# A change to a kernel

A Trainium2 kernel in raw Bass. Each change is traced through the code before it is run; then its result is given, and at the end why.

## The inputs

From the reference program:

~~~python
kernel_name = 'mk_seq_preln_d1_jaxref_r8_ea6a46'
_drawn_inputs = setup_inputs
def setup_inputs(seed: int=0):
    np.random.seed(seed)
    _w = jnp.asarray
    def _L0_attn_setup():
        import jax, jax.numpy as jnp
        import numpy as np
        NQ, NKV, HD, SW = (32, 8, 64, 64)
        QM = NQ // NKV
        def _rope_tables(L):
            inv_freq = (1.0 / 1024.0) ** jnp.linspace(0.0, 1.0, HD // 4)
            inv_freq = jnp.concatenate([inv_freq, jnp.zeros(HD // 4)])
            theta = jnp.arange(L, dtype=jnp.float32)[:, None] * inv_freq[None, :]
            return (jnp.cos(theta), jnp.sin(theta))
        def _apply_rope(x, cos, sin):
            x1, x2 = jnp.split(x, 2, axis=-1)
            return jnp.concatenate([x1 * cos + x2 * sin, -x1 * sin + x2 * cos], axis=-1)
        key = jax.random.key(seed)
        k1, k2, k3 = jax.random.split(key, 3)
        B, L, D = (1, 256, 256)
        x = jax.random.normal(k1, (B, L, D), jnp.float32)
        W_qkv = jax.random.normal(k2, (D, (NQ + 2 * NKV) * HD), jnp.float32) * 0.02
        W_out = jax.random.normal(k3, (NQ * HD, D), jnp.float32) * 0.02
        s = jnp.zeros((1, NKV, QM), jnp.float32)
        return {'x': x, 'W_qkv': W_qkv, 'W_out': W_out, 's': s}
    _L0_attn_in = _L0_attn_setup()
    def _L0_ffn_setup():
        import math
        import jax, jax.numpy as jnp
        import numpy as np
        NUM_EXPERTS = 8
        TOP_K = 2
        CAP_FACTOR = 1.25
        D_MODEL = 256
        D_HIDDEN = 1024
        B, S = (4, 256)
        key = jax.random.key(seed)
        ks = jax.random.split(key, 6)
        x = jax.random.normal(ks[0], (B, S, D_MODEL), dtype=jnp.float32)
        gating_w = jax.random.normal(ks[1], (D_MODEL, NUM_EXPERTS), dtype=jnp.float32) * (1.0 / math.sqrt(D_MODEL))
        w1 = jax.random.normal(ks[2], (NUM_EXPERTS, D_MODEL, D_HIDDEN), dtype=jnp.float32) * (1.0 / math.sqrt(D_MODEL))
        b1 = jnp.zeros((NUM_EXPERTS, D_HIDDEN), dtype=jnp.float32)
        w2 = jax.random.normal(ks[3], (NUM_EXPERTS, D_HIDDEN, D_MODEL), dtype=jnp.float32) * (1.0 / math.sqrt(D_HIDDEN))
        b2 = jnp.zeros((NUM_EXPERTS, D_MODEL), dtype=jnp.float32)
        return {'x': x, 'gating_w': gating_w, 'w1': w1, 'b1': b1, 'w2': w2, 'b2': b2}
    _L0_ffn_in = _L0_ffn_setup()
    _d = {'L0_attn_x': _L0_attn_in['x'], 'L0_attn_W_qkv': _L0_attn_in['W_qkv'], 'L0_attn_W_out': _L0_attn_in['W_out'], 'L0_attn_s': _L0_attn_in['s'], 'L0_ffn_gating_w': _L0_ffn_in['gating_w'], 'L0_ffn_w1': _L0_ffn_in['w1'], 'L0_ffn_b1': _L0_ffn_in['b1'], 'L0_ffn_w2': _L0_ffn_in['w2'], 'L0_ffn_b2': _L0_ffn_in['b2']}
    _x0 = _d['L0_attn_x']
    _d['L0_attn_x'] = jax.random.normal(jax.random.fold_in(jax.random.key(seed), 1), (4, 512, 256), dtype=_x0.dtype)
    del _x0
    return _d
def setup_inputs(seed=0):
    import zlib
    import numpy as np
    out = dict(_drawn_inputs(seed))
    spreads = {'L0_attn_s': (0.0, 0.1), 'L0_ffn_b1': (0.0, 0.1), 'L0_ffn_b2': (0.0, 0.1)}
    factors = {}
    for name, (base, spread) in spreads.items():
        noise = np.random.default_rng([zlib.crc32(name.encode()), seed]).standard_normal(out[name].shape)
        drawn = base * np.exp(spread * noise) if base else spread * noise
        out[name] = jnp.asarray(drawn.astype(out[name].dtype))
    for name, factor in factors.items():
        out[name] = (out[name] * factor).astype(out[name].dtype)
    return out
~~~

## The kernel

This version passes the check below. Parts that the changes do not touch are left out, as marked.

~~~python
from contextlib import ExitStack
import concourse.bass as bass
from concourse import mybir
from concourse.alu_op_type import AluOpType as ALU
F32 = mybir.dt.float32
F32R = mybir.dt.float32r
U32 = mybir.dt.uint32
ACT = mybir.ActivationFunctionType
AX = mybir.AxisListType.X
P = 128
B, L, D = 4, 512, 256
T = B * L
TILES = T // P
TPB = L // P
KC = D // P
NKV, QM, HD = 8, 4, 64
NQ = NKV * QM
GROUPS = B * NKV
BAND = 64
GW = QM * HD + 2 * HD
# ... lines 21 to 23 left out
E, HID, CAP, TOPK = 8, 1024, 640, 2
HC = HID // P
SLOTT = CAP // P
HALF = CAP // 2
EPS = 1e-5
# ... lines 29 to 35 stand in the diff
BLOCKS = L // BLK
# ... lines 37 to 47 stand in the diff
            return c.enter_context(nc.sbuf_tensor(name, shape, dt))
        banks = [ctx.enter_context(nc.psum_tensor(f"bank{i}", [P, 512], F32)) for i in range(8)]
        FFN2 = banks[3:8]
        PV, SCORE, PROJ, QKT = banks[0:4], banks[4:7], banks[7], banks[7]
        SCORE_OF = [(1, 2), (0, 1), (2, 0), (1, 2), (0, 1), (2, 0), (1, 2), (1, 0)]
        LN_TILES = TILES - TPB
        x_sb = sb("x_sb", [P, TILES, D])
        identity = sb("identity", [P, P])
        stats = sb("stats", [P, LN_TILES, 6])
        mean_var = sb("mean_var", [P, LN_TILES, 2])
        var_eps = sb("var_eps", [P, LN_TILES])
        std = sb("std", [P, LN_TILES])
        rstd0 = sb("rstd0", [P, LN_TILES])
# ... lines 61 to 67 stand in the diff
        iota8 = sb("iota8", [P, E])
        logit_max = sb("logit_max", [P, TPB])
        gates = sb("gates", [P, TPB, E])
        gate_sum = sb("gate_sum", [P, TPB])
        top_val = sb("top_val", [P, TPB, 8])
# ... lines 73 to 79 stand in the diff
        prefix = sb("prefix", [P, TPB, E])
        picked = sb("picked", [P, TPB, TOPK, E])
        position = sb("position", [P, TPB, TOPK])
        valid = sb("valid", [P, TPB, TOPK])
# ... lines 84 to 91 stand in the diff
        s_w_hi = sem("s_w_hi")
        s_w_lo = sem("s_w_lo")
# ... lines 94 to 105 left out
        s_sink = sem("s_sink")
        s_denom = sem("s_denom")
# ... lines 108 to 114 stand in the diff
        s_norm_turned = sem("s_norm_turned")
        s_xT_hi = sem("s_xT_hi")
# ... lines 117 to 134 left out
        s_residual = sem("s_residual")
        s_zero_rows = sem("s_zero_rows")
# ... lines 137 to 145 left out
        s_scattered = sem("s_scattered")
        s_w1_in = sem("s_w1_in")
        s_w2_in = sem("s_w2_in")
        s_b1_turned = sem("s_b1_turned")
        s_b1 = sem("s_b1")
        s_w1_hi = sem("s_w1_hi")
# ... lines 152 to 158 stand in the diff
        s_hidden = sem("s_hidden")
        s_relu = sem("s_relu")
        s_hidden_hi = sem("s_hidden_hi")
# ... lines 162 to 172 stand in the diff
        w_lo = [sb(f"w_lo{i}", [P, KC, GW], F32R, c=actx) for i in range(2)]
        wo_sb = sb("wo_sb", [P, NKV * 2, D], c=actx)
        xcur = sb("xcur", [P, 2, KC, L], F32R, c=actx)
        MASK_W = 2 * L - P
# ... lines 177 to 200 left out
        mctx = ExitStack()
        w1_raw = sb("w1_raw", [P, KC, HID], c=mctx)
        w2_raw = sb("w2_raw", [P, HC, D], c=mctx)
        b1_rows = sb("b1_rows", [E * HC, P], c=mctx)
        b1_sb = sb("b1_sb", [P, E, HC], c=mctx)
        b1_cur = sb("b1_cur", [P, HC], c=mctx)
        b2_sb = sb("b2_sb", [P, E, D], c=mctx)
        w1_hi = sb("w1_hi", [P, KC, HID], F32R, c=mctx)
# ... lines 209 to 223 stand in the diff
            "dve": [s_heads, s_residual],
        }
        def start_ahead(eng, name):
            for s in AHEAD[name]:
                eng.sem_inc(s, 1)
        def later(n):
# ... lines 230 to 235 stand in the diff
        PV_AT, at = {}, 0
        for n, blocks in [(18, 3), (20, 4), (22, 4), (24, 5)]:
# ... lines 238 to 265 left out
        LOGITS_AT = 16 + 15
        SHIFT_AT = 32
# ... lines 268 to 273 stand in the diff
            b, t = divmod(n, TPB)
            if b == 0:
                return xcur[:, part, :, t * P:(t + 1) * P]
            return (probs_t[1][:, (b - 1) * TPB:b * TPB, :]
                    [:, part * KC:(part + 1) * KC, t * P:(t + 1) * P].bitcast(F32R))
        NORM_BANKS = banks[0:4]
# ... lines 280 to 283 left out
        def _(sp):
            sp.dma_start(x_sb[:, 0:TPB, :], x_rows[:, 0:TPB, :]).then_inc(s_x_in[0], 16)
            QW, KW = NQ * HD, NKV * HD
            w_rows = w_qkv.rearrange("(c p) n -> p c n", p=P)
            def load_w(g, j):
# ... lines 289 to 291 left out
                sp.dma_start(w_raw[j][:, :, 0:QM * HD],
                             w_rows[:, :, bass.ds(k * (QM * HD), QM * HD)]).then_inc(s_w_in[j], 16)
                sp.dma_start(w_raw[j][:, :, QM * HD:QM * HD + HD],
                             w_rows[:, :, bass.ds(k * HD + QW, HD)]).then_inc(s_w_in[j], 16)
                sp.dma_start(w_raw[j][:, :, QM * HD + HD:GW],
                             w_rows[:, :, bass.ds(k * HD + (QW + KW), HD)]).then_inc(s_w_in[j], 16)
# ... lines 298 to 307 left out
            def spread_recip(g):
# ... lines 309 to 313 left out
                for p in range(PAIRS):
                    sp.dma_start(recip_wide[p * HD:(p + 1) * HD, :, :].rearrange("p a (c i) -> p a c i", i=BLK),
                                 recip_rows.rearrange("(x a c) i -> x a c i", x=1, a=QUADS)[:, :, p * 8:p * 8 + 8, :]
                                 .broadcast_to([HD, QUADS, 8, BLK])).then_inc(s_recip_in, 16)
# ... lines 318 to 333 left out
            for b in range(1, B):
# ... lines 335 to 337 left out
                             ).then_inc(s_parts_out, 16)
                if b == 1:
# ... lines 340 to 347 stand in the diff
                if g + 3 < GROUPS:
                    load_w(g + 3, (g + 3) % 2)
                spread_v(g + 1, (g + 1) % 2, (g + 1) // 2)
                b, last_of_batch = divmod(g + 2, NKV)
# ... lines 352 to 399 stand in the diff
            def own(ins):
                steps[0] += 1
                ins.then_inc(s_pool, 1)
                pool.wait_ge(s_pool, steps[0])
# ... lines 404 to 410 stand in the diff
                    pool.wait_ge(s_proj, (g - 1) * TPB)
                nc.gpsimd.tensor_copy(w_hi[j][:, :, :], w_raw[j][:, :, :]).then_inc(s_w_hi, 1)
# ... lines 413 to 417 left out
            for a in range(QUADS):
                rows = mask[a * BLK:(a + 1) * BLK, :].rearrange("p (t c j) -> p t c j", c=QUADS, j=BLK)
                own(nc.gpsimd.affine_select(out=rows, in_=rows, compare_op=ALU.is_ge, fill=0.0,
                                            base=P * a + (TPB - 1) * BLK,
                                            pattern=[[-BLK, 2 * TPB - 1], [-P, QUADS], [-1, BLK]], channel_multiplier=1))
                own(nc.gpsimd.affine_select(out=rows, in_=rows, compare_op=ALU.is_ge, fill=0.0,
                                            base=BAND - 1 - (P * a + (TPB - 1) * BLK),
                                            pattern=[[BLK, 2 * TPB - 1], [P, QUADS], [1, BLK]], channel_multiplier=-1))
            pool.sem_inc(s_const, 1)
            before_group = steps[0]
            ROT_STEPS = 4
            def rotate(g, t):
# ... lines 430 to 439 left out
                base = before_group + q * ROT_STEPS
                nc.gpsimd.tensor_tensor(a, rot, cos.broadcast_to([P, NH, 2, RH]), ALU.mult).then_inc(s_pool, 1)
                nc.gpsimd.tensor_tensor(c[:, :, 0, :], rot[:, :, 1, :], sin.broadcast_to([P, NH, RH]),
                                        ALU.mult).then_inc(s_pool, 1)
                nc.gpsimd.tensor_tensor(c[:, :, 1, :], rot[:, :, 0, :], nsin.broadcast_to([P, NH, RH]),
                                        ALU.mult).then_inc(s_pool, 1)
                pool.wait_ge(s_pool, base + 3)
                nc.gpsimd.tensor_tensor(rot, a, c, ALU.add).then_inc(s_pool, 1)
                pool.wait_ge(s_pool, base + 4)
                nc.gpsimd.tensor_copy(src[:, NH * HD:GW], src[:, QM * HD:NH * HD]).then_inc(s_rot, 1)
            pool.wait_ge(s_small_in, 16)
            def pool_step(n, g, j):
                if n in ROT_AT:
                    t = ROT_AT[n]
                    rotate(g, t)
# ... lines 455 to 465 stand in the diff
            for t in range(TPB):
                rotate(0, t)
# ... lines 468 to 470 left out
            nc.gpsimd.iota(iota8[:, :], pattern=[[1, E]], base=0, channel_multiplier=0,
                           allow_small_or_imprecise_dtypes=True)
            nc.gpsimd.memset(before[:, :], 1.0).then_inc(s_pool2, 1)
            pool.wait_ge(s_pool2, 1)
# ... lines 475 to 498 stand in the diff
                act.wait_ge(s_var, n + 1)
                nc.scalar.activation(std[:, 0:(TPB, LN_TILES)[n]], var_eps[:, 0:(TPB, LN_TILES)[n]],
                                     ACT.Sqrt).then_inc(s_std, 1)
            def norm_hi(n):
                act.wait_ge(s_norm_turned, n + 1)
                nc.scalar.activation(xT_part(n, 0), NORM_BANKS[n % 4][:, 0:D].rearrange("p (c q) -> p c q", c=KC),
                                     ACT.Copy).then_inc(s_xT_hi, 1)
            def proj_out(g, t):
# ... lines 507 to 513 left out
                nc.scalar.activation(v_next[:, t, :], PROJ[:, GW - HD:GW], ACT.Copy).then_inc(s_proj_out, 1)
            def qk_out(g, j, t):
                act.wait_ge(s_qk_turned, g * TPB + t + 1)
                nc.scalar.activation(qk_blocks[j][:, :, :, t, :],
                                     QKT[:, 0:3 * P].rearrange("p (s c i) -> p s c i", s=3, i=BLK),
                                     ACT.Copy).then_inc(s_qk_ready, 1)
# ... lines 520 to 550 left out
            def act_route(r, b, last):
# ... lines 552 to 554 left out
                if r in X2T_AT:
                    half = X2T_AT[r]
                    act.wait_ge(s_norm2_turned, b + 1)
                    act.wait_ge(s_zero_rows, 16)
                    nc.scalar.activation(x2T[:, half * 4:half * 4 + 4, :],
                                         PV[2 + half][:, :].rearrange("p (c q) -> p c q", c=4),
                                         ACT.Copy).then_inc(s_x2T, 1)
                if r == SHIFT_AT + 1:
                    act.wait_ge(s_shifted, b + 1)
                    nc.scalar.activation(gates[:, :, :], gates[:, :, :], ACT.Exp).then_inc(s_gate_exp, 1)
            all_periods(act, act_step, act_route)
            act.wait_ge(s_residual, 2 * GROUPS + 1)
            act.wait_ge(s_b1_turned, 1)
            nc.scalar.activation(b1_sb[:, :, :], PV[3][:, 0:E * HC].rearrange("p (e c) -> p e c", e=E),
                                 ACT.Copy).then_inc(s_b1, 1)
            act.wait_ge(s_b1, 1)
            def w1_split(e):
                act.wait_ge(s_w1_in, e * 16 + 16)
                if later(e):
                    act.wait_ge(s_hidden, e * HC)
# ... lines 575 to 582 stand in the diff
                    act.wait_ge(s_expert, e * SLOTT)
                nc.scalar.activation(w2_hi[:, :, :], w2_raw[:, :, :], ACT.Copy).then_inc(s_w2_hi, 1)
            def slots_split(e):
                for c in range(3):
                    act.wait_ge(s_slots_turned, e * 3 + (c + 1))
                    n0, n1 = c * 512, min(KC * CAP, c * 512 + 512)
                    nc.scalar.activation(slots_hi[:, n0:n1], banks[c][:, 0:n1 - n0],
                                         ACT.Copy).then_inc(s_slots_hi, 1)
            def relus(e, with_w2):
                act.wait_ge(s_b1, e + 2)
                for c in range(HC):
                    n = e * HC + c
                    act.wait_ge(s_hidden, n + 1)
                    if later(n - 1):
                        act.wait_ge(s_hidden_lo, n - 1)
                    for half in range(2):
                        ins = nc.scalar.activation(hidden[c % 2][:, half * HALF:(half + 1) * HALF],
                                                   banks[4 + 2 * (c % 2) + half][:, 0:HALF], ACT.Relu,
                                                   bias=b1_cur[:, c:c + 1])
# ... lines 602 to 615 stand in the diff
            ln_steps, route_steps = [0], [0]
            def ln(ins):
                ln_steps[0] += 1
                ins.then_inc(s_ln, 1)
                dve.wait_ge(s_ln, ln_steps[0])
            def var_of(tiles):
                nc.vector.tensor_scalar(var_eps[:, 0:tiles], mean_var[:, 0:tiles, 1], EPS, None, ALU.add).then_inc(s_var, 1)
# ... lines 623 to 629 left out
            def layernorm(n, first, tiles):
                for t in range(tiles):
                    if t % TPB == 0:
                        dve.wait_ge(s_x_in[(first + t) // TPB], 16)
                    ln(nc.vector.bn_stats(stats[:, t, :], x_sb[:, first + t, :]))
                    ln(nc.vector.bn_aggr(mean_var[:, t, :], stats[:, t, :]))
                var_of(tiles)
                rstd_of(n, tiles)
# ... lines 638 to 644 stand in the diff
                nc.vector.tensor_tensor(xT_part(n, 1), NORM_BANKS[n % 4][:, 0:D].rearrange("p (c q) -> p c q", c=KC),
                                        xT_part(n, 0).bitcast(F32), ALU.subtract).then_inc(s_xT_lo, 1)
            def sinks(g, j):
                cols = sink_all[:, bass.ds((g % NKV) * QM, QM)]
                nc.vector.tensor_copy(sink_cur[:, j, :], cols).then_inc(s_sink, 1)
                nc.vector.tensor_scalar(sink_neg[:, j, :], cols, -1.0, None, ALU.mult).then_inc(s_sink, 1)
            def dve_step(n, g, j):
                if n == -1:
                    sinks(g, j)
                if 0 <= n < UNITS:
# ... lines 655 to 659 left out
                    nc.vector.tensor_tensor_reduce(
                        probs[n % RING][:, :], SCORE[SCORE_OF[n // 2][n % 2]][:, :], mask[:, L - P - t * P:2 * L - P - t * P], -SCALE,
                        sink_neg[:, j, h:h + 1], ALU.add, ALU.min, neg_max[j][:, n:n + 1]).then_inc(s_neg_max, 1)
                u = n - 3
                if 0 <= u < UNITS and u % 2 == 0:
                    h, t = head_tile(u)
                    dve.wait_ge(s_probs, g * UNITS + u + 2)
                    if u == 0 and g == 1:
                        dve.wait_ge(s_parts_out, 16 * (B - 1))
# ... lines 669 to 694 left out
                if n in HEADS_AT:
# ... lines 696 to 701 left out
                    for a in (2 * half, 2 * half + 1):
                        ins = nc.vector.tensor_tensor(
# ... lines 704 to 730 left out
            def dve_route(r, b, last):
                def step(ins):
                    route_steps[0] += 1
                    ins.then_inc(s_route, 1)
                    dve.wait_ge(s_route, route_steps[0])
                if r in STATS_AT:
                    t = STATS_AT[r]
                    dve.wait_ge(s_residual, b * (2 * NKV) + (2 * NKV + t // 2))
# ... lines 739 to 744 left out
                if r == NORM2_AT:
# ... lines 746 to 752 stand in the diff
                    logits = PV[2][:, 0:TPB * E].rearrange("p (t e) -> p t e", e=E)
                    step(nc.vector.tensor_reduce(logit_max[:, :], logits, AX, ALU.max))
                    nc.vector.tensor_tensor(gates[:, :, :], logits,
                                            logit_max[:, :].unsqueeze(2).broadcast_to([P, TPB, E]),
# ... lines 757 to 763 left out
                if r == TOP_AT:
                    for t in range(TPB):
                        nc.vector.max(top_val[:, t, :], gates[:, t, :]).then_inc(s_top, 1)
                if r == TOP_AT:
                    dve.wait_ge(s_top, b * (2 * TPB) + TPB)
                    for t in range(TPB):
                        nc.vector.max_index(top_idx[:, t, :], top_val[:, t, :], gates[:, t, :]).then_inc(s_top, 1)
                    dve.wait_ge(s_top, b * (2 * TPB) + 2 * TPB)
                    step(nc.vector.tensor_copy(top_e[:, :, :], top_idx[:, :, 0:TOPK]))
                if r == INDEX_AT:
                    for c in range(TOPK):
                        ins = nc.vector.tensor_tensor(onehot[:, :, c, :],
                                                      iota8[:, :].unsqueeze(1).broadcast_to([P, TPB, E]),
                                                      top_e[:, :, c].unsqueeze(2).broadcast_to([P, TPB, E]), ALU.is_equal)
                    step(ins)
                    nc.vector.tensor_tensor(count[:, :, :], onehot[:, :, 0, :], onehot[:, :, 1, :],
                                            ALU.add).then_inc(s_count, 1)
                if r == TOP_W_AT:
# ... lines 782 to 789 stand in the diff
                    sums_of = PV[3][:, 0:2 * TPB * E].rearrange("p (s t e) -> p s t e", s=2, e=E)
                    for t in range(TPB):
                        step(nc.vector.tensor_tensor(prefix[:, t, :], sums_of[:, 0, t, :], placed[:, :], ALU.add))
                        ins = nc.vector.tensor_tensor(placed[:, :], placed[:, :], sums_of[:, 1, t, :], ALU.add)
                        if t + 1 < TPB:
                            step(ins)
                    ins.then_inc(s_place, 1)
                if r == PLACE_AT:
                    step(nc.vector.tensor_tensor(picked[:, :, :, :], onehot[:, :, :, :],
                                                 prefix[:, :, :].unsqueeze(2).broadcast_to([P, TPB, TOPK, E]),
                                                 ALU.mult))
                    step(nc.vector.tensor_reduce(position[:, :, :], picked[:, :, :, :], AX, ALU.add))
                if r == SLOT_AT:
                    nc.vector.tensor_scalar(valid[:, :, :], position[:, :, :], float(CAP), None, ALU.is_lt)
# ... lines 804 to 816 stand in the diff
            all_periods(dve, dve_step, dve_route)
            def slots_split(e):
                for c in range(3):
                    n0, n1 = c * 512, min(KC * CAP, c * 512 + 512)
                    dve.wait_ge(s_slots_hi, e * 3 + (c + 1))
                    nc.vector.tensor_tensor(slots_lo[:, n0:n1], banks[c][:, 0:n1 - n0],
                                            slots_hi[:, n0:n1].bitcast(F32), ALU.subtract).then_inc(s_slots_lo, 1)
            def hidden_split(e):
                if later(e):
                    dve.wait_ge(s_expert, e * SLOTT)
                for c in range(HC):
                    n = e * HC + c
                    dve.wait_ge(s_relu, n + 1)
                    nc.vector.tensor_copy(hidden_hi[:, c, :], hidden[c % 2][:, :]).then_inc(s_hidden_hi, 1)
                    dve.wait_ge(s_hidden_hi, n + 1)
                    nc.vector.tensor_tensor(hidden_lo[:, c, :], hidden[c % 2][:, :],
# ... lines 833 to 871 stand in the diff
            pe.wait_ge(s_const, 2)
            def turn_norm(n):
# ... lines 874 to 876 left out
                for kc in range(KC):
                    ins = nc.tensor.transpose(NORM_BANKS[n % 4][:, kc * P:(kc + 1) * P],
                                              xn2[:, n % TPB, kc * P:(kc + 1) * P], identity[:, :])
                ins.then_inc(s_norm_turned, 1)
            def project(g, j, t):
                q = g * TPB + t
                if t == 0:
# ... lines 884 to 886 left out
                    else:
                        pe.wait_ge(s_xcur, (g // NKV) * 16)
# ... lines 889 to 892 left out
                for kc in range(KC):
                    for m, (part, w) in enumerate([(0, w_hi[j]), (0, w_lo[j]), (1, w_hi[j])]):
                        ins = nc.tensor.matmul(PROJ[:, 0:GW], xcur[:, part, kc, t * P:(t + 1) * P],
                                               w[:, kc, :], start=(kc == 0 and m == 0), stop=(kc == KC - 1 and m == 2))
                ins.then_inc(s_proj, 1)
            def turn_qk(g, t):
# ... lines 899 to 904 left out
                for s in range(PAIRS + 1):
                    ins = nc.tensor.transpose(QKT[:, s * P:(s + 1) * P], src[:, s * P:(s + 1) * P], identity[:, :])
                ins.then_inc(s_qk_turned, 1)
            def pe_step(n, g, j):
# ... lines 909 to 919 left out
                if n in PV_AT:
# ... lines 921 to 929 left out
                    for blk in PV_AT[n]:
                        c, d = divmod(blk, TPB)
                        for a in range(QUADS):
                            rows = slice(a * BLK, (a + 1) * BLK)
                            for p in range(PAIRS):
                                ins = nc.tensor.matmul(PV[a][p * HD:(p + 1) * HD, 0:2 * P],
# ... lines 936 to 942 left out
                if n in Y_AT:
                    half = Y_AT[n]
                    pe.wait_ge(s_heads, 2 * g + half + 1 + 1)
                    for a in (2 * half, 2 * half + 1):
                        for h in range(2):
                            ins = nc.tensor.matmul(
# ... lines 949 to 970 left out
            pe.wait_ge(s_xT_lo, B * TPB)
            pe.wait_ge(s_wo_in, 64)
            pe.wait_ge(s_gate_in, 16)
            pe.wait_ge(s_const, 4)
            def pe_route(r, b, last):
                if r == TURN2_AT:
                    pe.wait_ge(s_norm2, b * TPB + TPB)
                    pe.wait_ge(s_heads, 2 * (b * NKV + NKV if last else b * NKV + NKV + 1) + 1)
                    for t in range(TPB):
                        for kc in range(KC):
                            m = t * KC + kc
                            ins = nc.tensor.transpose(PV[2 + m // 4][:, (m % 4) * P:(m % 4 + 1) * P],
                                                      xn2[:, t, kc * P:(kc + 1) * P], identity[:, :])
                    ins.then_inc(s_norm2_turned, 1)
                if r == LOGITS_AT:
                    pe.wait_ge(s_x2T, b * 2 + 2)
                    for t in range(TPB):
                        for kc in range(KC):
                            ins = nc.tensor.matmul(PV[2][:, t * E:(t + 1) * E], x2T[:, t * KC + kc, :],
                                                   gate_sb[:, kc, :], start=(kc == 0), stop=(kc == KC - 1))
                    ins.then_inc(s_logits, 1)
                if r == COUNT_AT:
                    pe.wait_ge(s_count, b + 1)
                    pe.wait_ge(s_heads, 2 * (b * NKV + NKV if last else b * NKV + NKV + 2) + 1)
                    for s, w in enumerate((before, ones)):
                        ins = nc.tensor.matmul(PV[3][:, s * TPB * E:(s + 1) * TPB * E], w[:, :],
                                               count[:, :, :].rearrange("p t e -> p (t e)"), start=True, stop=True)
                    ins.then_inc(s_prefix, 1)
            all_periods(pe, pe_step, pe_route)
            pe.wait_ge(s_bias_in, 32)
# ... lines 1001 to 1014 stand in the diff
            W2X = [(hidden_hi, w2_hi), (hidden_hi, w2_lo), (hidden_lo, w2_hi)]
            def to_hidden(e):
                pe.wait_ge(s_slots_lo, e * 3 + 3)
                pe.wait_ge(s_w1_lo, e + 1)
                for c in range(HC):
                    n = e * HC + c
                    if c < 2 and later(e):
                        pe.wait_ge(s_expert_sb, e * SLOTT - (2 if c == 0 else 0))
                    if later(n - 1):
                        pe.wait_ge(s_relu, n - 1)
                    for half in range(2):
                        for kc in range(KC):
                            for m, (w, a) in enumerate(W1X):
                                at = kc * CAP + half * HALF
                                ins = nc.tensor.matmul(banks[4 + 2 * (c % 2) + half][:, 0:HALF],
                                                       w[:, kc, c * P:(c + 1) * P], a[:, at:at + HALF],
                                                       start=(kc == 0 and m == 0), stop=(kc == KC - 1 and m == 2))
                    ins.then_inc(s_hidden, 1)
            def to_rows(e):
                pe.wait_ge(s_w2_lo, e + 1)
                for s in range(SLOTT):
                    for c in range(HC):
                        if s == 0:
                            pe.wait_ge(s_hidden_lo, e * HC + (c + 1))
                        for m, (a, w) in enumerate(W2X):
                            ins = nc.tensor.matmul(FFN2[s][:, 0:D], a[:, c, s * P:(s + 1) * P], w[:, c, :],
                                                   start=(c == 0 and m == 0), stop=(c == HC - 1 and m == 2))
# ... lines 1042 to 1056 stand in the diff
    theta = np.arange(L, dtype=np.float32)[:, None] * freq[None, :]
    tables = np.stack([np.cos(theta), np.sin(theta), -np.sin(theta)], axis=1).astype(np.float32)
# ... lines 1059 to 1077 left out
~~~

## The check

Each version is built for the chip and then run in the instruction-level simulator with its race detector on. The run must end, and the outputs must be finite and agree with the reference within bounds. A version can fail by a data race, a semaphore race, a deadlock, NaN or inf, wrong values, a read of memory that it has not written, or a refusal by the build. The simulator fills memory that was never written with NaN and refuses most reads of bytes that still belong to an earlier tile. The race detector takes semaphore waits and drains, with what follows from them, as order. Queue order serves between TensorE's matmuls and transposes, except in the row-tile case below; on another engine it does not order a compute instruction's write after an earlier compute instruction's read, whatever the distance. It also counts as data races, when nothing orders them, two engines on one PSUM bank and 32-partition quadrant, reads included; two matmuls from different row tiles of one tiling mode into one bank and quadrant; and two Pool instructions in which different Q7 cores both read or both write the same 16 partitions, the cores being counted from each operand's start partition. A wait on an engine's compute instruction covers its earlier compute instructions. Most reads of SBUF or PSUM bytes last written under another tensor's name are refused, padding included.

## Change 1, to the kernel above

~~~diff
--- before.py
+++ after.py
@@ -29,7 +29,7 @@
 SCALE = HD ** -0.5
 MASKED = -3.0e38
 NOWHERE = 1.0e6
-CHUNK, RING5 = 2, 4
+ROW = D + 1 + E
 RING = 8
 BLK = 32
 QUADS = P // BLK
@@ -37,11 +37,10 @@
 def moe_layer(nc, x, w_qkv, w_out, sink, gate_w, w1, b1, w2, b2, rope, out):
     ctx = ExitStack()
     with ctx:
-        slot_rows = nc.dram_tensor("slot_rows", (E * CAP, D), F32, kind="Internal").ap()
+        slot_rows = nc.dram_tensor("slot_rows", (E * CAP, ROW), F32, kind="Internal").ap()
         v_rows = nc.dram_tensor("v_rows", (P, TPB * HD), F32, kind="Internal").ap()
         recip_rows = nc.dram_tensor("recip_rows", (P, BLK), F32, kind="Internal").ap()
         x_parts = nc.dram_tensor("x_parts", (B, P, 2 * KC * L), F32, kind="Internal").ap()
-        expert_rows = nc.dram_tensor("expert_rows", (E * CAP, D), F32, kind="Internal").ap()
         def sem(name):
             return ctx.enter_context(nc.semaphore(name))
         def sb(name, shape, dt=F32, c=ctx):
@@ -61,7 +60,7 @@
         newton = sb("newton", [P, LN_TILES])
         rstd = sb("rstd", [P, LN_TILES])
         gate_sb = sb("gate_sb", [P, KC, E])
-        xn2 = sb("xn2", [P, TPB, D])
+        xn2 = sb("xn2", [P, TPB, ROW])
         x2T = sb("x2T", [P, TPB * KC, P])
         before = sb("before", [P, P])
         ones = sb("ones", [P, P])
@@ -73,7 +72,6 @@
         top_idx = sb("top_idx", [P, TPB, 8], U32)
         top_e = sb("top_e", [P, TPB, TOPK])
         top_sum = sb("top_sum", [P, TPB])
-        top_w = sb("top_w", [P, TPB, TOPK])
         onehot = sb("onehot", [P, TPB, TOPK, E])
         count = sb("count", [P, TPB, E])
         placed = sb("placed", [P, E])
@@ -84,8 +82,6 @@
         slot_f = sb("slot_f", [P, TPB, TOPK])
         skip_f = sb("skip_f", [P, TPB, TOPK])
         scatter_idx = sb("scatter_idx", [P, TPB * TOPK], U32)
-        gather_idx = sb("gather_idx", [P, TILES * TOPK], U32)
-        item_w = sb("item_w", [P, TILES * TOPK])
         s_const = sem("s_const")
         s_x_in = [sem(f"s_x_in{b}") for b in range(B)]
         s_w_in = [sem(f"s_w_in{i}") for i in range(2)]
@@ -108,7 +104,6 @@
         s_place = sem("s_place")
         s_route = sem("s_route")
         s_top = sem("s_top")
-        s_first = sem("s_first")
         s_var = sem("s_var")
         s_std = sem("s_std")
         s_norm = sem("s_norm")
@@ -152,7 +147,7 @@
         s_w1_lo = sem("s_w1_lo")
         s_w2_hi = sem("s_w2_hi")
         s_w2_lo = sem("s_w2_lo")
-        s_slots_in = sem("s_slots_in")
+        s_slots_in = [sem(f"s_slots_in{i}") for i in range(2)]
         s_slots_turned = sem("s_slots_turned")
         s_slots_hi = sem("s_slots_hi")
         s_slots_lo = sem("s_slots_lo")
@@ -162,11 +157,10 @@
         s_hidden_lo = sem("s_hidden_lo")
         s_expert = sem("s_expert")
         s_expert_sb = sem("s_expert_sb")
-        s_expert_out = sem("s_expert_out")
-        s_last_out = sem("s_last_out")
-        s_gathered = [sem(f"s_gathered{i}") for i in range(RING5)]
-        s_combined = sem("s_combined")
-        s_out = [sem(f"s_out{i}") for i in range(RING5)]
+        s_weighted = sem("s_weighted")
+        s_ids = sem("s_ids")
+        s_out_init = sem("s_out_init")
+        s_added = sem("s_added")
         actx = ExitStack()
         w_raw = [sb(f"w_raw{i}", [P, KC, GW], c=actx) for i in range(2)]
         w_hi = [sb(f"w_hi{i}", [P, KC, GW], F32R, c=actx) for i in range(2)]
@@ -209,15 +203,13 @@
         w1_lo = sb("w1_lo", [P, KC, HID], F32R, c=mctx)
         w2_hi = sb("w2_hi", [P, HC, D], F32R, c=mctx)
         w2_lo = sb("w2_lo", [P, HC, D], F32R, c=mctx)
-        slots = sb("slots", [P, SLOTT, D], c=mctx)
+        slots = [sb(f"slots{i}", [P, SLOTT, ROW], c=mctx) for i in range(2)]
         slots_hi = sb("slots_hi", [P, KC * CAP], F32R, c=mctx)
         slots_lo = sb("slots_lo", [P, KC * CAP], F32R, c=mctx)
         hidden = [sb(f"hidden{i}", [P, CAP], c=mctx) for i in range(2)]
         hidden_hi = sb("hidden_hi", [P, HC, CAP], F32R, c=mctx)
         hidden_lo = sb("hidden_lo", [P, HC, CAP], F32R, c=mctx)
         expert_sb = sb("expert_sb", [P, SLOTT, D], c=mctx)
-        gathered = [sb(f"gathered{i}", [P, CHUNK * TOPK, D], c=mctx) for i in range(RING5)]
-        combined = [sb(f"combined{i}", [P, CHUNK, D], c=mctx) for i in range(RING5)]
         mctx.close()
         AHEAD = {
             "pe": [s_pv, s_y],
@@ -230,6 +222,7 @@
             return not isinstance(n, int) or n > 0
         x_rows = x.rearrange("b (t p) d -> p (b t) d", p=P)
         out_rows = out.rearrange("b (t p) d -> p (b t) d", p=P)
+        out_tokens = out.rearrange("b l d -> (b l) d")
         PROJ_AT = {-16: 0, -14: 1, -8: 2, -6: 3}
         QK_AT = {-12: 0, -10: 1, -4: 2, -2: 3}
         QK_OUT_AT = {n - 1: t for n, t in QK_AT.items()}
@@ -268,6 +261,7 @@
         GATES_AT, TOP_AT, INDEX_AT, TOP_W_AT = 34, 35, 37, 39
         COUNT_AT = 32 + 12
         PLACE_AT, SLOT_AT = 32 + 13, 32 + 15
+        IDS_AT = 32 + 8
         SCATTER_AT = {48 + 2 * c: c for c in range(TPB * TOPK)}
         ROUTE_STEPS = 64
         def xT_part(n, part):
@@ -340,8 +334,12 @@
                     spread_v(0, 0, 0)
             sp.wait_ge(s_const, 3)
             sp.dma_start(slot_rows.rearrange("(p j) d -> p j d", p=P),
-                         x2T[:, 0:KC, :].rearrange("p c d -> p (c d)").unsqueeze(1)
-                         .broadcast_to([P, E * CAP // P, D])).then_inc(s_zero_rows, 16)
+                         x2T[:, 0:KC + 1, :].rearrange("p c d -> p (c d)")[:, 0:ROW].unsqueeze(1)
+                         .broadcast_to([P, E * CAP // P, ROW])).then_inc(s_zero_rows, 16)
+            def out_init(b):
+                sp.wait_ge(s_residual, (b + 1) * 2 * NKV + 1)
+                sp.dma_start(out_rows[:, b * TPB:(b + 1) * TPB, :],
+                             x_sb[:, b * TPB:(b + 1) * TPB, :]).then_inc(s_out_init, 16)
             for g in range(GROUPS - 1):
                 if g > 0:
                     spread_recip(g - 1)
@@ -352,48 +350,34 @@
                 if last_of_batch == 0 and b < B:
                     sp.wait_ge(s_parts_out, 16 * (B - 1))
                     sp.dma_start(xcur[:, :, :, :].rearrange("p a c q -> p (a c q)").bitcast(F32), x_parts[b]).then_inc(s_xcur, 16)
+                if g % NKV == 1 and g > NKV:
+                    out_init(g // NKV - 1)
             sp.wait_ge(s_proj, GROUPS * TPB)
             sp.dma_start(w1_raw[:, :, :], w1[0].rearrange("(c p) n -> p c n", p=P)).then_inc(s_w1_in, 16)
             sp.dma_start(w2_raw[:, :, :], w2[0].rearrange("(c p) n -> p c n", p=P)).then_inc(s_w2_in, 16)
             spread_recip(GROUPS - 2)
             spread_recip(GROUPS - 1)
-            sp.wait_ge(s_residual, 2 * GROUPS + 1)
+            out_init(B - 1)
             sp.dma_start(b1_rows[:, :], b1.rearrange("e (c p) -> (e c) p", p=P)).then_inc(s_bias_in, 16)
             sp.dma_start(b2_sb[:, :, :].rearrange("p e d -> p (e d)"),
                          b2.rearrange("(a e) d -> a (e d)", a=1).partition_broadcast(P)
                          .rearrange("p a n -> p (a n)")).then_inc(s_bias_in, 16)
             sp.wait_ge(s_scattered, 16 * TILES * TOPK)
             def slots_in(e):
-                sp.dma_start(slots[:, :, :], slot_rows[bass.ds(e * CAP, CAP), :]
-                             .rearrange("(p j) d -> p j d", j=SLOTT)).then_inc(s_slots_in, 16)
-            def rows_out(e):
-                sp.wait_ge(s_expert_sb, SLOTT * e + SLOTT)
-                sp.dma_start(expert_rows[bass.ds(e * CAP, CAP), :].rearrange("(p j) d -> p j d", j=SLOTT),
-                             expert_sb[:, :, :]).then_inc(s_expert_out, 16)
+                if e > 1:
+                    sp.wait_ge(s_added, (e - 1) * SLOTT * 16)
+                sp.dma_start(slots[e % 2][:, :, :], slot_rows[e * CAP:(e + 1) * CAP, :]
+                             .rearrange("(p j) d -> p j d", j=SLOTT)).then_inc(s_slots_in[e % 2], 16)
             slots_in(0)
-            with sp.Fori(0, E - 1) as e:
-                sp.wait_ge(s_slots_turned, e * 3 + 3)
+            for e in range(E - 1):
                 slots_in(e + 1)
                 sp.wait_ge(s_w1_hi, e + 1)
                 sp.wait_ge(s_w1_lo, e + 1)
-                sp.dma_start(w1_raw[:, :, :], w1[bass.ds(e + 1, 1)].rearrange("a (c p) n -> p (a c) n", p=P)
-                             ).then_inc(s_w1_in, 16)
+                sp.dma_start(w1_raw[:, :, :], w1[e + 1].rearrange("(c p) n -> p c n", p=P)).then_inc(s_w1_in, 16)
                 sp.wait_ge(s_w2_hi, e + 1)
                 sp.wait_ge(s_w2_lo, e + 1)
-                sp.dma_start(w2_raw[:, :, :], w2[bass.ds(e + 1, 1)].rearrange("a (c p) n -> p (a c) n", p=P)
-                             ).then_inc(s_w2_in, 16)
-                rows_out(e)
-            for s in range(SLOTT):
-                sp.wait_ge(s_expert_sb, SLOTT * (E - 1) + s + 1)
-                sp.dma_start(expert_rows[(E - 1) * CAP:E * CAP, :].rearrange("(p j) d -> p j d", j=SLOTT)[:, s, :],
-                             expert_sb[:, s, :]).then_inc(s_last_out, 16)
-            with sp.Fori(0, TILES // CHUNK // RING5) as turn:
-                for i in range(RING5):
-                    sp.wait_ge(s_combined, turn * RING5 + (i + 1))
-                    sp.dma_start(out_rows[:, bass.ds((turn * RING5 + i) * CHUNK, CHUNK), :],
-                                 combined[i][:, :, :]).then_inc(s_out[i], 16)
-            for i in range(RING5):
-                sp.wait_ge(s_out[i], 16 * (TILES // CHUNK // RING5))
+                sp.dma_start(w2_raw[:, :, :], w2[e + 1].rearrange("(c p) n -> p c n", p=P)).then_inc(s_w2_in, 16)
+            sp.wait_ge(s_added, E * SLOTT * 16)
         @block.gpsimd
         def _(pool):
             steps = [0]
@@ -404,7 +388,8 @@
             own(nc.gpsimd.memset(identity[:, :], 0.0))
             nc.gpsimd.affine_select(out=identity[:, :], in_=identity[:, :], compare_op=ALU.not_equal, fill=1.0,
                                     base=0, pattern=[[-1, P]], channel_multiplier=1).then_inc(s_const, 1)
-            nc.gpsimd.memset(x2T[:, 0:KC, :], 0.0).then_inc(s_const, 1)
+            own(nc.gpsimd.memset(x2T[:, 0:KC + 1, :], 0.0))
+            nc.gpsimd.memset(x2T[:, KC, 0:1].bitcast(U32), int(NOWHERE)).then_inc(s_const, 1)
             def split(g, j, half):
                 pool.wait_ge(s_w_in[j], half * 48 + 48)
                 if later(g - 1):
@@ -455,11 +440,17 @@
                     if t == 1 and g + 1 < GROUPS:
                         split(g + 1, 1 - j, (g + 1) // 2)
             def pool_route(r, b, last):
+                if r == IDS_AT:
+                    if b > 0:
+                        pool.wait_ge(s_scattered, b * (16 * TPB * TOPK))
+                    nc.gpsimd.iota(xn2[:, :, D:D + 1].bitcast(U32), pattern=[[P, TPB], [0, 1]], base=b * L,
+                                   channel_multiplier=1).then_inc(s_ids, 1)
                 if r in SCATTER_AT:
                     c = SCATTER_AT[r]
                     if c == 0:
                         pool.wait_ge(s_routed, b + 1)
                         pool.wait_ge(s_zero_rows, 16)
+                        pool.wait_ge(s_ids, b + 1)
                     nc.gpsimd.indirect_dma_start(
                         slot_rows, bass.IndirectOffsetOnAxis(ap=scatter_idx[:, c:c + 1], axis=0),
                         xn2[:, c // TOPK, :], None, bounds_check=E * CAP - 1, oob_is_err=False).then_inc(s_scattered, 16)
@@ -475,24 +466,27 @@
             nc.gpsimd.affine_select(out=before[:, :], in_=before[:, :], compare_op=ALU.is_gt, fill=0.0, base=0,
                                     pattern=[[1, P]], channel_multiplier=-1).then_inc(s_const, 1)
             all_periods(pool, pool_step, pool_route)
-            with pool.Fori(0, E) as e:
+            def add_rows(e):
+                pool.wait_ge(s_out_init, 16 * B)
+                if e > 0:
+                    pool.wait_ge(s_added, e * SLOTT * 16)
+                for s in range(SLOTT):
+                    pool.wait_ge(s_weighted, e * SLOTT + s + 1)
+                    nc.gpsimd.indirect_dma_start(
+                        out_tokens, bass.IndirectOffsetOnAxis(ap=slots[e % 2][:, s, D:D + 1].bitcast(U32), axis=0),
+                        expert_sb[:, s, :], None, bounds_check=T - 1, oob_is_err=False,
+                        compute_op=ALU.add).then_inc(s_added, 16)
+            for e in range(E):
                 pool.wait_ge(s_w1_hi, e + 1)
                 nc.gpsimd.tensor_tensor(w1_lo[:, :, :], w1_raw[:, :, :], w1_hi[:, :, :].bitcast(F32),
                                         ALU.subtract).then_inc(s_w1_lo, 1)
+                if e > 0:
+                    add_rows(e - 1)
                 pool.wait_ge(s_w2_hi, e + 1)
                 nc.gpsimd.tensor_tensor(w2_lo[:, :, :], w2_raw[:, :, :], w2_hi[:, :, :].bitcast(F32),
                                         ALU.subtract).then_inc(s_w2_lo, 1)
-            pool.wait_ge(s_expert_out, 16 * (E - 1))
-            pool.wait_ge(s_last_out, 16 * SLOTT)
-            for q in range(TILES // CHUNK):
-                i = q % RING5
-                if later(q - RING5 + 1):
-                    pool.wait_ge(s_combined, q - RING5 + 1)
-                for c in range(CHUNK * TOPK):
-                    n = q * CHUNK * TOPK + c
-                    nc.gpsimd.indirect_dma_start(
-                        gathered[i][:, c, :], None, expert_rows,
-                        bass.IndirectOffsetOnAxis(ap=gather_idx[:, n:n + 1], axis=0)).then_inc(s_gathered[i], 16)
+            add_rows(E - 1)
+            pool.wait_ge(s_added, E * SLOTT * 16)
         @block.scalar
         def _(act):
             def root(n):
@@ -575,8 +569,7 @@
                 nc.scalar.activation(w1_hi[:, :, :], w1_raw[:, :, :], ACT.Copy).then_inc(s_w1_hi, 1)
                 if later(e):
                     act.wait_ge(s_relu, e * HC)
-                nc.scalar.activation(b1_cur[:, :], b1_sb[:, bass.ds(e, 1), :].rearrange("p a c -> p (a c)"),
-                                     ACT.Copy).then_inc(s_b1, 1)
+                nc.scalar.activation(b1_cur[:, :], b1_sb[:, e, :], ACT.Copy).then_inc(s_b1, 1)
             def w2_split(e):
                 act.wait_ge(s_w2_in, e * 16 + 16)
                 if later(e):
@@ -602,14 +595,20 @@
                     ins.then_inc(s_relu, 1)
                     if c == 1 and with_w2:
                         w2_split(e)
+            def weigh(e):
+                for s in range(SLOTT):
+                    act.wait_ge(s_expert_sb, e * SLOTT + s + 1)
+                    nc.scalar.activation(expert_sb[:, s, :], expert_sb[:, s, :], ACT.Copy,
+                                         scale=slots[e % 2][:, s, D + 1 + e:D + 2 + e]).then_inc(s_weighted, 1)
             w1_split(0)
             w2_split(0)
-            slots_split(0)
-            relus(0, False)
-            with act.Fori(1, E) as e:
+            for e in range(E):
                 slots_split(e)
-                w1_split(e)
-                relus(e, True)
+                if e > 0:
+                    w1_split(e)
+                    weigh(e - 1)
+                relus(e, e > 0)
+            weigh(E - 1)
         @block.vector
         def _(dve):
             start_ahead(dve, "dve")
@@ -638,7 +637,7 @@
             def normalise(n, t):
                 if n >= TPB:
                     dve.wait_ge(s_norm_turned, n - TPB + 1)
-                nc.vector.tensor_scalar(xn2[:, n % TPB, :], x_sb[:, n, :], mean_var[:, t, 0:1],
+                nc.vector.tensor_scalar(xn2[:, n % TPB, 0:D], x_sb[:, n, :], mean_var[:, t, 0:1],
                                         rstd[:, t:t + 1], ALU.subtract, ALU.mult).then_inc(s_norm, 1)
             def norm_lo(n):
                 dve.wait_ge(s_xT_hi, n + 1)
@@ -746,7 +745,7 @@
                     for t in range(TPB):
                         if t == 0 and later(b):
                             dve.wait_ge(s_scattered, b * (16 * TPB * TOPK))
-                        nc.vector.tensor_scalar(xn2[:, t, :], x_sb[:, b * TPB + t, :], mean_var[:, t, 0:1],
+                        nc.vector.tensor_scalar(xn2[:, t, 0:D], x_sb[:, b * TPB + t, :], mean_var[:, t, 0:1],
                                                 rstd[:, t:t + 1], ALU.subtract, ALU.mult).then_inc(s_norm2, 1)
                 if r == SHIFT_AT:
                     dve.wait_ge(s_logits, b + 1)
@@ -782,8 +781,8 @@
                     step(nc.vector.tensor_tensor(top_sum[:, :], top_val[:, :, 0], top_val[:, :, 1], ALU.add))
                     step(nc.vector.tensor_scalar(top_sum[:, :], top_sum[:, :], 1e-8, None, ALU.add))
                     step(nc.vector.reciprocal(top_sum[:, :], top_sum[:, :]))
-                    nc.vector.tensor_tensor(top_w[:, :, :], top_val[:, :, 0:TOPK],
-                                            top_sum[:, :].unsqueeze(2).broadcast_to([P, TPB, TOPK]), ALU.mult)
+                    nc.vector.tensor_tensor(xn2[:, :, D + 1:ROW], gates[:, :, :],
+                                            top_sum[:, :].unsqueeze(2).broadcast_to([P, TPB, E]), ALU.mult)
                 if r == PLACE_AT:
                     dve.wait_ge(s_prefix, b + 1)
                     dve.wait_ge(s_place, b + 1)
@@ -804,13 +803,8 @@
                     nc.vector.tensor_scalar(slot_f[:, :, :], top_e[:, :, :], float(CAP), None, ALU.mult)
                     step(nc.vector.tensor_scalar(position[:, :, :], position[:, :, :], float(CAP - 1), None, ALU.min))
                 if r == SLOT_AT:
-                    nc.vector.tensor_tensor(item_w[:, bass.ds(b * (TPB * TOPK), TPB * TOPK)]
-                                            .rearrange("p (t c) -> p t c", c=TOPK),
-                                            top_w[:, :, :], valid[:, :, :], ALU.mult)
                     nc.vector.tensor_scalar(skip_f[:, :, :], valid[:, :, :], -NOWHERE, NOWHERE, ALU.mult, ALU.add)
                     step(nc.vector.tensor_tensor(slot_f[:, :, :], slot_f[:, :, :], position[:, :, :], ALU.add))
-                    nc.vector.tensor_copy(gather_idx[:, bass.ds(b * (TPB * TOPK), TPB * TOPK)]
-                                          .rearrange("p (t c) -> p t c", c=TOPK), slot_f[:, :, :])
                     nc.vector.tensor_tensor(scatter_idx[:, :].rearrange("p (t c) -> p t c", c=TOPK), slot_f[:, :, :],
                                             skip_f[:, :, :], ALU.add).then_inc(s_routed, 1)
             dve.wait_ge(s_const, 4)
@@ -833,39 +827,18 @@
                                             hidden_hi[:, c, :].bitcast(F32), ALU.subtract).then_inc(s_hidden_lo, 1)
             def rows_out(e):
                 if later(e):
-                    dve.wait_ge(s_expert_out, e * 16)
+                    dve.wait_ge(s_added, e * SLOTT * 16)
                 for s in range(SLOTT):
                     dve.wait_ge(s_expert, e * SLOTT + (s + 1))
                     nc.vector.tensor_tensor(expert_sb[:, s, :], FFN2[s][:, 0:D],
-                                            b2_sb[:, bass.ds(e, 1), :].rearrange("p a d -> p (a d)"),
-                                            ALU.add).then_inc(s_expert_sb, 1)
+                                            b2_sb[:, e, :], ALU.add).then_inc(s_expert_sb, 1)
             slots_split(0)
             hidden_split(0)
-            slots_split(1)
-            rows_out(0)
-            hidden_split(1)
-            with dve.Fori(1, E - 1) as e:
+            for e in range(E - 1):
                 slots_split(e + 1)
                 rows_out(e)
                 hidden_split(e + 1)
             rows_out(E - 1)
-            for q in range(TILES // CHUNK):
-                i, lap = q % RING5, q // RING5
-                dve.wait_ge(s_gathered[i], 16 * CHUNK * TOPK * (lap + 1))
-                if later(16 * lap):
-                    dve.wait_ge(s_out[i], 16 * lap)
-                for t in range(CHUNK):
-                    n = q * CHUNK + t
-                    nc.vector.scalar_tensor_tensor(combined[i][:, t, :], gathered[i][:, 2 * t, :],
-                                                   item_w[:, 2 * n:2 * n + 1], x_sb[:, n, :],
-                                                   ALU.mult, ALU.add).then_inc(s_first, 1)
-                dve.wait_ge(s_first, CHUNK * (q + 1))
-                for t in range(CHUNK):
-                    n = q * CHUNK + t
-                    ins = nc.vector.scalar_tensor_tensor(combined[i][:, t, :], gathered[i][:, 2 * t + 1, :],
-                                                         item_w[:, 2 * n + 1:2 * n + 2], combined[i][:, t, :],
-                                                         ALU.mult, ALU.add)
-                ins.then_inc(s_combined, 1)
         @block.tensor
         def _(pe):
             start_ahead(pe, "pe")
@@ -1001,14 +974,14 @@
             pe.wait_ge(s_place, B + 1)
             nc.tensor.transpose(PV[3][:, 0:E * HC], b1_rows[:, :], identity[0:E * HC, 0:E * HC]).then_inc(s_b1_turned, 1)
             def turn_slots(e):
-                pe.wait_ge(s_slots_in, e * 16 + 16)
+                pe.wait_ge(s_slots_in[e % 2], (e // 2) * 16 + 16)
                 if later(e):
                     pe.wait_ge(s_slots_lo, e * 3)
                     pe.wait_ge(s_hidden, e * HC)
                 for m in range(KC * SLOTT):
                     kc, s = divmod(m, SLOTT)
                     ins = nc.tensor.transpose(banks[m // 4][:, (m % 4) * P:(m % 4 + 1) * P],
-                                              slots[:, s, kc * P:(kc + 1) * P], identity[:, :])
+                                              slots[e % 2][:, s, kc * P:(kc + 1) * P], identity[:, :])
                     if m % 4 == 3 or m == KC * SLOTT - 1:
                         ins.then_inc(s_slots_turned, 1)
             W1X = [(w1_hi, slots_hi), (w1_hi, slots_lo), (w1_lo, slots_hi)]
@@ -1042,15 +1015,11 @@
                     ins.then_inc(s_expert, 1)
             turn_slots(0)
             pe.wait_ge(s_b1, 1)
-            to_hidden(0)
-            turn_slots(1)
-            to_rows(0)
-            with pe.Fori(1, E - 1) as e:
+            for e in range(E):
                 to_hidden(e)
-                turn_slots(e + 1)
+                if e + 1 < E:
+                    turn_slots(e + 1)
                 to_rows(e)
-            to_hidden(E - 1)
-            to_rows(E - 1)
 def rope_tables():
     import numpy as np
     freq = (np.float32(1.0 / 1024.0) ** np.linspace(0.0, 1.0, RH, dtype=np.float32)).astype(np.float32)
~~~

### Trace

1. The hunks in order.
 - Constants: `ROW = D + 1 + E` = 265. `slot_rows` becomes 5120 x 265 and `expert_rows` goes.
 - `xn2` becomes `[P, 4, 265]`. `top_w`, `gather_idx`, `item_w` and `s_first` go.
 - `s_slots_in` becomes a pair. `s_weighted`, `s_ids`, `s_out_init` and `s_added` are new; the output and gather semaphores go.
 - `slots` becomes two buffers of `[P, 5, 265]`. `gathered` and `combined` go. `out_tokens` and `IDS_AT` = 40 are new.
 - SP: a wider initial fill of `slot_rows`, `out_init`, and an unrolled expert loop.
 - Pool: an extra memset in `x2T`, an iota of token ids, and accumulating scatters `add_rows`.
 - ACT: `weigh` scales `expert_sb` in place. DVE: weights go into `xn2`, the combine goes. PE: unrolled, slot parity.

2. Initial fill. The memset covers `x2T[:, 0:3, :]`, 384 columns, inside `own`, which waits. Then `x2T[:, KC, 0:1].bitcast(U32)` puts integer 1000000 at flat column 256 = D. The DMA source takes columns 0:265, all written. `s_const` still gets one increment from the identity and one here, so `pe.wait_ge(s_const, 2)` and SP's wait for 3 keep their meaning. The additional `own` raises `steps[0]` before `before_group = steps[0]` reads it, so the rotation waits shift with it. ACT overwrites `x2T` only after `s_zero_rows` 16.

3. Who writes the 265 columns of `xn2` before a scatter? DVE writes 0:256 at NORM2, Pool writes 256 at r=40, DVE writes 257:265 at r=39. Scatter column 0 at r=48 waits `s_routed` b+1, on a later DVE instruction that covers both DVE writes, and `s_ids` b+1. Nothing is unwritten.

4. Could the next batch overwrite `xn2` under a scatter? For b=1 the iota waits `s_scattered` 128 = 16*4*2, all eight scatters of batch 0; b=3 waits 384. The DVE weight write follows the NORM2 wait with the same count. The iota touches column 256 only, while PE's transposes read 0:256, so no bytes are shared.

5. Is `b` an integer in `if b > 0` and `base=b*L`? Neighbouring printed code tests `g == 1` and `g + 1 < GROUPS` in Python, while `later` accepts non-integers. `all_periods` is left out. The printed comparisons point to integers, so there is no failure to follow here.

6. Values. Iota gives b*512 + 128t + p, the row of `out_tokens` for `x_rows[p, b*4+t]`. The weights are `gates` times 1/`top_sum`; `top_val` is drawn from the same `gates`, so the column of a chosen expert equals the old `top_w`. `gates` is not rewritten between r=35 and r=39 in printed lines. Items over capacity are never scattered, which matches the old zero weight. An empty slot has weight 0 and id 1000000, above T-1 = 2047, and is skipped under `oob_is_err=False`.

7. Layout of `slots`: partition p, index s holds row e*640 + 5p + s. The transpose takes `slots[e % 2][:, s, ...]`, the expert output lands in `expert_sb[:, s, :]`, and the offset is `slots[e % 2][:, s, D:D + 1]`. Row and token agree. The ids' tiny float bit patterns never enter arithmetic: transposes read columns 0:256, and the scale reads columns 257+e.

8. Reuse of the slot buffers. `slots_in(2)` waits `s_added` 80, all adds of expert 0, which imply `s_weighted` 5, hence ACT's scale reads and, through `s_expert_sb` and `s_expert`, PE's transposes of expert 0. `slots_in(7)` waits 480, experts 0 to 5. PE waits `s_slots_in[0]` at 16, 32, 48, 64 for e=0,2,4,6, and the other likewise. Two loads on one semaphore are never in flight together, since the second needs the first one's consumers.

9. `expert_sb`: DVE writes s and increments `s_expert_sb`; ACT waits e*5+s+1 and scales in place; Pool waits `s_weighted` e*5+s+1 and reads. DVE's `rows_out(1)` waits `s_added` 80, `rows_out(7)` 560. Each next write is behind the DMA's read.

10. Can accumulating scatters collide? The Trainium skill's DMA page says an accumulate reads then writes later, and that overlapping ones lose data. Within one expert a token appears once, as its two choices are different experts, so five in-flight DMAs name 640 distinct rows. Between experts Pool waits `s_added` e*80, the full total. Before expert 0 it waits `s_out_init` 64, all four copies. The same page lets accumulate run only from GpSimd, which is the issuer, with fp32 on both sides.

11. `out_init` runs at g=9, 17, 25 for b=0, 1, 2 and after the loop for b=3, waiting `s_residual` 17, 33, 49, 65. One is the head start and 16 increments belong to each batch; 65 equals the old `2 * GROUPS + 1`. The residual stats of batch 0 are consumed before r=31, before the period of group 9, and `spread_v(10)` is already issued, so SP's stall at g=9 blocks nothing needed for group 7's residual.

12. Deadlock test of the expert loop, e=1. SP: `slots_in(1)`, then w1 and w2 of expert 1 after the splits of 0, then `slots_in(2)` waits 80. PE: `to_hidden(0)`, `turn_slots(1)`, `to_rows(0)` needs `s_w2_lo` 1, which Pool gives in trip 0. DVE: `slots_split(1)`, then `rows_out(0)`. ACT: `slots_split(1)`, `w1_split(1)`, `weigh(0)`. Pool: w1_lo of 1, `add_rows(0)`, reaching 80. SP proceeds. Trip e=4: `weigh(3)` needs `rows_out(3)`, needing 240 from `add_rows(2)` in Pool's trip 3, behind `weigh(2)` of ACT's trip 3, before `relus(3)`. No cycle. Last trip: `weigh(7)`, `add_rows(7)`, total 640, awaited by SP and Pool.

13. Overlay memory. The second `slots` shifts later tensors over old attention space. Loads come after `s_residual` 65 and `s_scattered` 1024, past the attention readers; `w1_raw` and `w2_raw` precede `slots` and keep their relative place. Every byte of both `slots` buffers is DMA-written before use. 24 KiB of rings leave per partition, against about 5.5 KiB gained.

14. Weighing. No fault is found. The riskiest new access is the accumulating scatter into `out_tokens`; it is closed by distinct tokens within an expert, `pool.wait_ge(s_added, e * SLOTT * 16)` between experts and `pool.wait_ge(s_out_init, 16 * B)` before the first. What remains open is the omitted period driver. The forecast is a pass.

Verdict before the run: it passes the check (chance of passing: 77 in 100).

### Result

The version passed the check. It also gave the right result on a Trainium2 chip.

## Why change 1 passed

A near version failed with a semaphore race:

~~~text
SemaphoreRace: PE (I-15429) waits for semaphore $170 s_slots_in >= 16, which can be met by SP (I-729) (incremented it to 16) and also by SP (I-730) (incremented it to 32): on hardware the wait may pass after either.
~~~

From that version to this one:

~~~diff
--- before.py
+++ after.py
@@ -148,5 +148,5 @@
         s_w2_hi = sem("s_w2_hi")
         s_w2_lo = sem("s_w2_lo")
-        s_slots_in = sem("s_slots_in")
+        s_slots_in = [sem(f"s_slots_in{i}") for i in range(2)]
         s_slots_turned = sem("s_slots_turned")
         s_slots_hi = sem("s_slots_hi")
@@ -368,5 +368,5 @@
                     sp.wait_ge(s_added, (e - 1) * SLOTT * 16)
                 sp.dma_start(slots[e % 2][:, :, :], slot_rows[e * CAP:(e + 1) * CAP, :]
-                             .rearrange("(p j) d -> p j d", j=SLOTT)).then_inc(s_slots_in, 16)
+                             .rearrange("(p j) d -> p j d", j=SLOTT)).then_inc(s_slots_in[e % 2], 16)
             slots_in(0)
             for e in range(E - 1):
@@ -975,5 +975,5 @@
             nc.tensor.transpose(PV[3][:, 0:E * HC], b1_rows[:, :], identity[0:E * HC, 0:E * HC]).then_inc(s_b1_turned, 1)
             def turn_slots(e):
-                pe.wait_ge(s_slots_in, e * 16 + 16)
+                pe.wait_ge(s_slots_in[e % 2], (e // 2) * 16 + 16)
                 if later(e):
                     pe.wait_ge(s_slots_lo, e * 3)
~~~

Expert loads run one ahead: SP issues `slots_in(0)` and then `slots_in(1)` with no wait between, because `if e > 1:` skips both. In the near version both add 16 to one `s_slots_in`, and PE's wait for 16 is the one the message names, met by SP I-729 or I-730. The Trainium skill's DMA page gives the rule: a DMA's increment arrives as up to 16 separate engine completions, so two DMAs in flight on one semaphore can fill a count before the first has landed. PE could then transpose `slots[0]` partly unloaded.

Here `.then_inc(s_slots_in[e % 2], 16)` and `pe.wait_ge(s_slots_in[e % 2], (e // 2) * 16 + 16)` give each buffer its own count: PE waits 16, 32, 48, 64 for experts 0, 2, 4, 6. The next load of the same parity is held by `sp.wait_ge(s_added, (e - 1) * SLOTT * 16)`, 80 for `slots_in(2)`. Those adds follow `s_weighted`, `s_expert_sb`, `s_expert` and PE's wait for `slots_in(0)`, so two loads of one parity are never in flight together. The same wait keeps ids, weights and transposed rows of the old expert intact until their last reader is done. A shared accumulate target is kept safe by full `s_added` waits between experts.

The trace in hindsight. The forecast was right. Step 8 decided it: separate parity counts, and a same-parity load only after the first one's consumers. Step 13 is false: "`s_scattered` 1024"; `16 * TILES * TOPK` is 16 * 16 * 2 = 512. Step 10 is false: the DMAs "name 640 distinct rows"; there are 5120 slots for at most 4096 items, so at least 1024 slots hold the shared id 1000000, which is skipped, and only the valid tokens of an expert are distinct. Step 5 and step 11's placing of the residual before group 9 rested on the left-out driver. The result shows no deadlock or race from either in the simulator, and the chip run gave the right values.

To carry over. When a load is moved one buffer ahead, check that no two DMAs in flight increment the same semaphore unless each wait on it counts both or neither, and that a load which a wait does not count is ordered after that wait or after the completion of the loads it counts.
